# A change to a kernel

A Trainium2 kernel in raw Bass. Each change is traced through the code before it is run; then its result is given, and at the end why.

## The inputs

From the reference program:

~~~python
kernel_name = 'mk_prb_d1_jaxref_r8_61b6e7'
_drawn_inputs = setup_inputs
def setup_inputs(seed: int=0):
    np.random.seed(seed)
    _w = jnp.asarray
    def _L0_attn_setup():
        import jax, jax.numpy as jnp
        import numpy as np
        B, T, D_MODEL, N_HEADS = (2, 256, 128, 16)
        HEAD_DIM = D_MODEL // N_HEADS
        CODE_SIZE = HEAD_DIM // 4
        key = jax.random.key(seed)
        k1, k2, k3, k4 = jax.random.split(key, 4)
        x = jax.random.normal(k1, (B, T, D_MODEL), dtype=jnp.float32)
        w_qkv = jax.random.normal(k2, (3 * D_MODEL, D_MODEL), dtype=jnp.float32) / np.sqrt(D_MODEL)
        w_out = jax.random.normal(k3, (D_MODEL, D_MODEL), dtype=jnp.float32) / np.sqrt(D_MODEL)
        fc_code = jax.random.normal(k4, (1, N_HEADS, CODE_SIZE, HEAD_DIM), dtype=jnp.float32)
        return {'x': x, 'w_qkv': w_qkv, 'w_out': w_out, 'fc_code': fc_code}
    _L0_attn_in = _L0_attn_setup()
    def _L0_ffn_setup():
        import jax, jax.numpy as jnp
        import numpy as np
        BLOCK = 16
        _GRID = jnp.array([0.0, 0.5, 1.0, 1.5, 2.0, 3.0, 4.0, 6.0], dtype=jnp.float32)
        _MID = jnp.array([0.25, 0.75, 1.25, 1.75, 2.5, 3.5, 5.0], dtype=jnp.float32)
        def fp4_quant_dequant(x):
            shape = x.shape
            xb = x.reshape(shape[:-1] + (shape[-1] // BLOCK, BLOCK))
            scale = jnp.max(jnp.abs(xb), axis=-1, keepdims=True) / 6.0
            scale = jnp.maximum(scale, jnp.float32(1e-12))
            xn = xb / scale
            idx = jnp.searchsorted(_MID, jnp.abs(xn))
            q = _GRID[idx] * jnp.sign(xn) * scale
            return q.reshape(shape)
        def fp4_linear(x, w):
            xq = fp4_quant_dequant(x)
            wq = fp4_quant_dequant(w)
            return jnp.einsum('bsk,nk->bsn', xq, wq)
        key = jax.random.key(seed)
        k1, k2, k3, k4 = jax.random.split(key, 4)
        H, I = (128, 352)
        x = jax.random.normal(k1, (4, 512, H), dtype=jnp.float32)
        w_gate = jax.random.normal(k2, (I, H), dtype=jnp.float32) * 0.02
        w_up = jax.random.normal(k3, (I, H), dtype=jnp.float32) * 0.02
        w_down = jax.random.normal(k4, (H, I), dtype=jnp.float32) * 0.02
        return {'x': x, 'w_gate': w_gate, 'w_up': w_up, 'w_down': w_down}
    _L0_ffn_in = _L0_ffn_setup()
    _d = {'L0_attn_x': _L0_attn_in['x'], 'L0_attn_w_qkv': _L0_attn_in['w_qkv'], 'L0_attn_w_out': _L0_attn_in['w_out'], 'L0_attn_fc_code': _L0_attn_in['fc_code'], 'L0_ffn_w_gate': _L0_ffn_in['w_gate'], 'L0_ffn_w_up': _L0_ffn_in['w_up'], 'L0_ffn_w_down': _L0_ffn_in['w_down']}
    _x0 = _d['L0_attn_x']
    _d['L0_attn_x'] = jax.random.normal(jax.random.fold_in(jax.random.key(seed), 1), (8, 512, 128), dtype=_x0.dtype)
    del _x0
    return _d
def setup_inputs(seed=0):
    import zlib
    import numpy as np
    out = dict(_drawn_inputs(seed))
    spreads = {}
    factors = {'L0_ffn_w_gate': 5.653, 'L0_ffn_w_up': 5.495, 'L0_ffn_w_down': 5.518}
    for name, (base, spread) in spreads.items():
        noise = np.random.default_rng([zlib.crc32(name.encode()), seed]).standard_normal(out[name].shape)
        drawn = base * np.exp(spread * noise) if base else spread * noise
        out[name] = jnp.asarray(drawn.astype(out[name].dtype))
    for name, factor in factors.items():
        out[name] = (out[name] * factor).astype(out[name].dtype)
    return out
~~~

## The kernel

This version passes the check below. Parts that the changes do not touch are left out, as marked.

~~~python
import concourse.bass as bass
from concourse import mybir
from contextlib import ExitStack
P = 128
BATCHES, T, D = 8, 512, 128
TILES = T // P
HEADS, HEAD, CODE = 16, 8, 2
HC = HEADS * CODE
KV = CODE * D
ROW = KV + HC
FF = 352
BLOCK = 16
XB, HB = D // BLOCK, FF // BLOCK
CHUNKS = 3
FFP = CHUNKS * P
UNITS, PAIR = 2, 2
WB = (2 * FFP + FF) // BLOCK
LN_EPS, DEN_EPS, MIN_SCALE, GRID_MAX = 1e-5, 1e-9, 1e-12, 6.0
HEAD_SCALE = HEAD ** -0.5
OFFSET = float(2 ** 22 + 13 * 2 ** 14)
SLOPE = (0.19 * 2 ** 22) ** 0.5
SHADE = 1.0 + 2.0 ** -22
ACT_NORM = 2
DEPTH = 1
def block_kernel(nc, x, w_qkv, w_out_t, code_t, w_gate, w_up, w_down, out):
    f32, bf16 = mybir.dt.float32, mybir.dt.bfloat16
    ALU, ACT, AX = mybir.AluOpType, mybir.ActivationFunctionType, mybir.AxisListType
    x_v = x.rearrange("b (p j) d -> b p (j d)", j=TILES)
    out_v = out.rearrange("b (p j) d -> b p (j d)", j=TILES)
    with ExitStack() as ctx:
        def sb(name, shape, dt=f32):
            return ctx.enter_context(nc.sbuf_tensor(name, shape, dt))
        def sem(name):
            return ctx.enter_context(nc.semaphore(name))
        ident = sb("ident", [P, P])
        before = sb("before", [P, P])
        head_of = sb("head_of", [P, HEADS])
        ones = sb("ones", [HC, P])
# ... lines 39 to 42 left out
        wv_t = sb("wv_t", [P, D])
        wo_t = sb("wo_t", [P, D])
        wqk_t = sb("wqk_t", [P, 2 * HC])
        w_raw = sb("w_raw", [P, 2 * FFP + FF])
        w_y = sb("w_y", [P, 2 * FFP + FF])
        w_s = sb("w_s", [P, 2 * FFP + FF])
        w_sq = sb("w_sq", [P, 2 * FFP + FF], bf16)
        w_q = sb("w_q", [P, 2 * FFP + FF], bf16)
        w_dq = sb("w_dq", [P, 2 * FFP + FFP])
        w_max = sb("w_max", [P, WB])
        w_scale = sb("w_scale", [P, WB])
        w_shaded = sb("w_shaded", [P, WB])
        w_recip = sb("w_recip", [P, WB])
# ... lines 56 to 66 left out
        xn_t = sb("xn_t", [P, 2, T])
# ... lines 68 to 75 left out
        xq = sb("xq", [P, 2, T])
        xq_t = sb("xq_t", [P, 2, T])
        v_sb = sb("v_sb", [P, 2, T])
        k_max = sb("k_max", [P, HC])
        k_negmax = sb("k_negmax", [HC, 1])
        k_diag = sb("k_diag", [HC, HC])
        kv = sb("kv", [P, 2, TILES, ROW])
        q_max = sb("q_max", [P, TILES, HEADS])
# ... lines 84 to 96 left out
        h_scale = sb("h_scale", [P, UNITS, PAIR * HB])
# ... lines 98 to 101 left out
        qh = sb("qh", [P, UNITS, PAIR * FF], bf16)
        hq = sb("hq", [P, UNITS, PAIR, FFP])
        hq_t = sb("hq_t", [P, 2, FFP])
        out_sb = sb("out_sb", [P, 2, T])
        def bank(name):
            return ctx.enter_context(nc.psum_tensor(name, [P, 512], f32))
        gate_ps = bank("gate_ps")
        up_ps = bank("up_ps")
        t_ps = bank("t_ps")
        a_ps = bank("a_ps")
        hq_ps = bank("hq_ps")
        out_ps = bank("out_ps")
        u_ps = ctx.enter_context(nc.psum_tensor("u_ps", [P, 2, 512], f32))
        codes_in = sem("codes_in")
        ffn_in = sem("ffn_in")
        pads_zero = sem("pads_zero")
        ones_set = sem("ones_set")
        masks_half = sem("masks_half")
        consts_ready = sem("consts_ready")
        code_ready = sem("code_ready")
        wqk_done = sem("wqk_done")
        wqk_ready = sem("wqk_ready")
        wmax_ready = sem("wmax_ready")
        wscale_ready = sem("wscale_ready")
        wrecip_ready = sem("wrecip_ready")
        wy_ready = sem("wy_ready")
        wsq_ready = sem("wsq_ready")
        ws_ready = sem("ws_ready")
        wgrid_ready = sem("wgrid_ready")
        wdq_ready = sem("wdq_ready")
        wt_done = sem("wt_done")
        wg_ready = sem("wg_ready")
        wu_ready = sem("wu_ready")
        wd_ready = sem("wd_ready")
# ... lines 136 to 157 left out
        v_done = sem("v_done")
        v_ready = sem("v_ready")
        qk_done = sem("qk_done")
        qmax_ready = sem("qmax_ready")
        qshift_ready = sem("qshift_ready")
        qexp_ready = sem("qexp_ready")
        qsum_ready = sem("qsum_ready")
        kmax_ready = sem("kmax_ready")
# ... lines 166 to 168 left out
        k_shifted = sem("k_shifted")
# ... lines 170 to 196 left out
        hq_ready = [sem(f"hq_ready{i}") for i in range(UNITS)]
# ... lines 198 to 203 left out
        def blocks(ap, n):
            return ap.rearrange("p (b k) -> p b k", b=n)
        def spread(ap, n):
            return ap.unsqueeze(2).broadcast_to([P, n, BLOCK])
        def pair(ap):
            return ap.rearrange("p (t n) -> p t n", t=PAIR)
        def codes(ap, s):
            return ap[:, 0:2 * TILES * HC].rearrange("p (j s c) -> p s j c", j=TILES, s=2)[:, s]
        def heads(ap):
            return ap.rearrange("p j (h w) -> p j h w", w=HEAD)
        def widen(ap):
            return ap.unsqueeze(3).broadcast_to([P, TILES, HEADS, HEAD])
        @block.sync
        def _(sp):
            sp.dma_start(x_all[:, 0, :], x_v[0]).then_inc(x_in[0], 16)
            sp.dma_start(wqk_raw[:, :, :], w_qkv[0:2 * D, :].rearrange("(s p) k -> p s k", p=P)).then_inc(codes_in, 16)
            sp.dma_start(code_sb[:, :], code_t).then_inc(codes_in, 16)
            sp.wait_ge(pads_zero, 1)
            for n, w in enumerate((w_gate, w_up)):
                sp.dma_start(w_raw[:, n * FFP:n * FFP + 2 * P].rearrange("p (c k) -> p c k", c=2),
                             w[0:2 * P, :].rearrange("(c p) k -> p c k", p=P)).then_inc(ffn_in, 16)
                sp.dma_start(w_raw[0:FF - 2 * P, n * FFP + 2 * P:(n + 1) * FFP], w[2 * P:FF, :]).then_inc(ffn_in, 16)
            sp.dma_start(w_raw[:, 2 * FFP:], w_down).then_inc(ffn_in, 16)
            sp.dma_start(wv_t[:, :], w_qkv[2 * D:3 * D, :]).then_inc(codes_in, 16)
            sp.dma_start(wo_t[:, :], w_out_t).then_inc(ffn_in, 16)
            for b in range(1, BATCHES):
                sp.dma_start(x_all[:, b, :], x_v[b]).then_inc(x_in[b], 16)
            for b in range(BATCHES):
                sp.wait_ge(out_ready, b + 1)
                sp.dma_start(out_v[b], out_sb[:, b % 2, :]).then_inc(stored[b % 2], 16)
            for s in stored:
                sp.wait_ge(s, 16 * (BATCHES // 2))
        @block.gpsimd
        def _(pool):
# ... lines 238 to 253 left out
                                    base=HEAD - 1, pattern=[[HEAD, HEADS]], channel_multiplier=-1).then_inc(consts_ready, 1)
            for step in range(BATCHES + DEPTH):
                if step == 0:
                    pool.wait_ge(wrecip_ready, 1)
                    nc.gpsimd.tensor_tensor(blocks(w_y[:, :], WB), blocks(w_raw[:, :], WB), spread(w_recip[:, :], WB), ALU.mult).then_inc(wy_ready, 1)
                    pool.wait_ge(wgrid_ready, 1)
                    nc.gpsimd.tensor_tensor(blocks(w_dq[:, 0:2 * FFP + FF], WB), blocks(w_q[:, :], WB), spread(w_scale[:, :], WB), ALU.mult).then_inc(wdq_ready, 1)
                b = step - 1
                if 0 <= b < BATCHES:
                    pool.wait_ge(hrecip_ready[0], b + 1)
                    nc.gpsimd.tensor_tensor(blocks(yh[:, 0, :], PAIR * HB), blocks(h[:, 0, :], PAIR * HB), spread(h_recip[:, 0, :], PAIR * HB),
                                            ALU.mult).then_inc(yh_ready[0], 1)
                    pool.wait_ge(qh_ready[0], b + 1)
                    for t in range(PAIR):
                        last = nc.gpsimd.tensor_tensor(blocks(hq[:, 0, t, 0:FF], HB), blocks(qh[:, 0, t * FF:(t + 1) * FF], HB),
                                                       spread(h_scale[:, 0, t * HB:(t + 1) * HB], HB), ALU.mult)
                    last.then_inc(hq_ready[0], 1)
                    pool.wait_ge(hrecip_ready[1], b + 1)
                    nc.gpsimd.tensor_tensor(blocks(yh[:, 1, :], PAIR * HB), blocks(h[:, 1, :], PAIR * HB), spread(h_recip[:, 1, :], PAIR * HB),
                                            ALU.mult).then_inc(yh_ready[1], 1)
                    pool.wait_ge(qh_ready[1], b + 1)
                    for t in range(PAIR):
                        last = nc.gpsimd.tensor_tensor(blocks(hq[:, 1, t, 0:FF], HB), blocks(qh[:, 1, t * FF:(t + 1) * FF], HB),
                                                       spread(h_scale[:, 1, t * HB:(t + 1) * HB], HB), ALU.mult)
                    last.then_inc(hq_ready[1], 1)
                b = step
                if 0 <= b < BATCHES:
                    p = b % 2
                    pool.wait_ge(meanvar_ready, b + 1)
                    nc.gpsimd.tensor_scalar(var_eps[:, :], meanvar[:, p, :, 1], 1.0, LN_EPS, ALU.mult, ALU.add).then_inc(vareps_ready, 1)
                    pool.wait_ge(vareps_ready, b + 1)
# ... lines 285 to 309 left out
        def _(act):
            for step in range(BATCHES + DEPTH):
                if step == 0:
                    act.wait_ge(wqk_done, 1)
                    nc.scalar.activation(wqk_t[:, :], out_ps[:, 0:2 * HC], ACT.Copy).then_inc(wqk_ready, 1)
                    act.wait_ge(wy_ready, 1)
                    nc.scalar.activation(w_sq[:, :], w_y[:, :], ACT.Square, scale=SLOPE).then_inc(wsq_ready, 1)
                    act.wait_ge(wt_done, 1)
                    nc.scalar.activation(wg_t[:, :], gate_ps[:, 0:FF], ACT.Copy).then_inc(wg_ready, 1)
                    nc.scalar.activation(wu_t[:, :], up_ps[:, 0:FF], ACT.Copy).then_inc(wu_ready, 1)
                    nc.scalar.activation(wd_t[:, :], hq_ps[:, 0:FFP], ACT.Copy).then_inc(wd_ready, 1)
                b = step - 1
                if 0 <= b < BATCHES:
                    act.wait_ge(gate_done[0], b + 1)
                    nc.scalar.activation(silu[:, 0, :], gate_ps[:, 0:FF], ACT.Silu).then_inc(silu_ready[0], 1)
                    act.wait_ge(gate_done[1], b + 1)
                    nc.scalar.activation(silu[:, 1, :], gate_ps[:, 0:FF], ACT.Silu).then_inc(silu_ready[1], 1)
# ... lines 327 to 347 left out
                if 0 <= b < BATCHES:
# ... lines 349 to 363 left out
                    nc.scalar.activation(u_ps[:, 0, :], sqx[:, :], ACT.Identity, bias=OFFSET).then_inc(ux_ready, 1)
                    act.wait_ge(xqt_done, b + 1)
                    nc.scalar.activation(xq_t[:, p, :], t_ps[:, :], ACT.Copy).then_inc(xqt_ready, 1)
                    act.wait_ge(v_done, b + 1)
                    nc.scalar.activation(v_sb[:, p, :], a_ps[:, :], ACT.Copy).then_inc(v_ready, 1)
                    act.wait_ge(qshift_ready, b + 1)
                    nc.scalar.activation(q_exp[:, p, :, :], q_shift[:, :, :], ACT.Exp).then_inc(qexp_ready, 1)
                    act.wait_ge(k_shifted, b + 1)
                    nc.scalar.activation(kv[:, p, :, KV:ROW], a_ps[:, 0:TILES * HC].rearrange("p (j c) -> p j c", j=TILES), ACT.Exp).then_inc(kexp_ready, 1)
                    act.wait_ge(ot_done, b + 1)
                    nc.scalar.activation(o_t[:, p, :], t_ps[:, :], ACT.Copy).then_inc(ot_ready, 1)
        @block.vector
        def _(dve):
# ... lines 377 to 379 left out
            for step in range(BATCHES + DEPTH):
                if step == 0:
                    dve.wait_ge(consts_ready, 1)
                    dve.wait_ge(codes_in, 3 * 16)
                    for c in range(CODE):
                        last = nc.vector.tensor_scalar(code_bd[:, c, :], head_of[:, :], code_sb[:, c:c + 1], HEAD_SCALE, ALU.mult, ALU.mult)
                    last.then_inc(code_ready, 1)
                    dve.wait_ge(ffn_in, 6 * 16)
                    nc.vector.tensor_reduce(w_max[:, :], blocks(w_raw[:, :], WB), AX.X, ALU.max, apply_absolute_value=True).then_inc(wmax_ready, 1)
                    dve.wait_ge(wmax_ready, 1)
                    nc.vector.tensor_scalar(w_shaded[:, :], w_max[:, :], SHADE / GRID_MAX, SHADE * MIN_SCALE, ALU.mult, ALU.max)
                    nc.vector.tensor_scalar(w_scale[:, :], w_max[:, :], 1.0 / GRID_MAX, MIN_SCALE, ALU.mult, ALU.max).then_inc(wscale_ready, 1)
                    dve.wait_ge(wscale_ready, 1)
                    nc.vector.reciprocal(w_recip[:, :], w_shaded[:, :]).then_inc(wrecip_ready, 1)
                    dve.wait_ge(wsq_ready, 1)
                    nc.vector.scalar_tensor_tensor(out=w_s[:, :], in0=w_sq[:, :], scalar=OFFSET, in1=w_y[:, :], op0=ALU.add, op1=ALU.subtract).then_inc(ws_ready, 1)
                    dve.wait_ge(ws_ready, 1)
                    nc.vector.scalar_tensor_tensor(out=w_q[:, :], in0=w_sq[:, :], scalar=OFFSET, in1=w_s[:, :], op0=ALU.add, op1=ALU.subtract).then_inc(wgrid_ready, 1)
                b = step - 1
                if 0 <= b < BATCHES:
                    p = b % 2
# ... lines 401 to 437 left out
                if 0 <= b < BATCHES:
# ... lines 439 to 462 left out
                    dve.wait_ge(ux_ready, b + 1)
                    nc.vector.tensor_tensor(sx[:, :], u_ps[:, 0, :], yx[:, :], ALU.subtract).then_inc(sx_ready, 1)
                    dve.wait_ge(sx_ready, b + 1)
                    nc.vector.tensor_tensor(qx[:, :], u_ps[:, 0, :], sx[:, :], ALU.subtract).then_inc(qx_ready, 1)
                    dve.wait_ge(qk_done, b + 1)
                    nc.vector.tensor_reduce(q_max[:, :, :], codes(a_ps, 0).rearrange("p j (c h) -> p j h c", c=CODE), AX.X, ALU.max).then_inc(qmax_ready, 1)
                    dve.wait_ge(qmax_ready, b + 1)
                    nc.vector.tensor_tensor(q_shift[:, :, :].rearrange("p j (c h) -> p j c h", c=CODE),
                                            codes(a_ps, 0).rearrange("p j (c h) -> p j c h", c=CODE),
                                            q_max[:, :, :].unsqueeze(2).broadcast_to([P, TILES, CODE, HEADS]), ALU.subtract).then_inc(qshift_ready, 1)
                    dve.wait_ge(qexp_ready, b + 1)
                    nc.vector.tensor_tensor(q_sum[:, p, :, :], q_exp[:, p, :, 0:HEADS], q_exp[:, p, :, HEADS:HC], ALU.add).then_inc(qsum_ready, 1)
                    nc.vector.tensor_reduce(k_max[:, :], codes(a_ps, 1).rearrange("p j c -> p c j"), AX.X, ALU.max).then_inc(kmax_ready, 1)
                    dve.wait_ge(kmaxt_done, b + 1)
                    nc.vector.tensor_reduce(k_negmax[:, :], t_ps[0:HC, 0:P], AX.X, ALU.max, negate=True).then_inc(knegmax_ready, 1)
                    dve.wait_ge(base_done, b + 1)
                    nc.vector.tensor_tensor(kv[:, p, 0:2, :], kv[:, p, 0:2, :], a_ps[:, 0:ROW].unsqueeze(1).broadcast_to([P, 2, ROW]), ALU.add).then_inc(base_added, 1)
                    dve.wait_ge(running_3, b + 1)
                    for c in range(CODE):
# ... lines 482 to 492 left out
        def _(pe):
            pe.wait_ge(consts_ready, 1)
            for step in range(BATCHES + DEPTH):
                if step == 0:
                    pe.wait_ge(codes_in, 3 * 16)
                    pe.wait_ge(code_ready, 1)
                    for s in range(2):
                        last = nc.tensor.matmul(out_ps[:, s * HC:(s + 1) * HC], wqk_raw[:, s, :],
                                                code_bd[:, :, :].rearrange("p c h -> p (c h)"), start=True, stop=True)
                    last.then_inc(wqk_done, 1)
                    pe.wait_ge(wdq_ready, 1)
                    for n, to in enumerate((gate_ps, up_ps, hq_ps)):
                        for c in range(CHUNKS):
                            last = nc.tensor.transpose(to[:, c * P:(c + 1) * P], w_dq[:, n * FFP + c * P:n * FFP + (c + 1) * P], ident[:, :])
                    last.then_inc(wt_done, 1)
                b = step - 1
                if 0 <= b < BATCHES:
                    p = b % 2
                    nc.tensor.matmul(gate_ps[:, 0:FF], xq_t[:, p, 0:P], wg_t[:, :], start=True, stop=True).then_inc(gate_done[0], 1)
                    nc.tensor.matmul(up_ps[:, 0:FF], xq_t[:, p, 0:P], wu_t[:, :], start=True, stop=True).then_inc(up_done[0], 1)
                    pe.wait_ge(silu_ready[0], b + 1)
# ... lines 514 to 523 left out
                    nc.tensor.matmul(up_ps[:, 0:FF], xq_t[:, p, 3 * P:4 * P], wu_t[:, :], start=True, stop=True).then_inc(up_done[3], 1)
                    pe.wait_ge(hq_ready[0], b + 1)
                    for c in range(CHUNKS):
                        last = nc.tensor.transpose(hq_ps[:, c * P:(c + 1) * P], hq[:, 0, 0, c * P:(c + 1) * P], ident[:, :])
                    last.then_inc(hqt_done[0], 1)
                    pe.wait_ge(hqt_ready[0], b + 1)
                    to = out_ps[:, 0:P]
                    nc.tensor.matmul(to, o_t[:, p, 0:P], wo_t[:, :], start=True, stop=False)
                    for c in range(CHUNKS):
                        last = nc.tensor.matmul(to, hq_t[:, 0, c * P:(c + 1) * P], wd_t[:, c * P:(c + 1) * P], start=False, stop=(c == CHUNKS - 1))
                    last.then_inc(tile_done[0], 1)
                    for c in range(CHUNKS):
                        last = nc.tensor.transpose(hq_ps[:, c * P:(c + 1) * P], hq[:, 0, 1, c * P:(c + 1) * P], ident[:, :])
                    last.then_inc(hqt_done[1], 1)
                    pe.wait_ge(hqt_ready[1], b + 1)
                    to = out_ps[:, P:2 * P]
                    nc.tensor.matmul(to, o_t[:, p, P:2 * P], wo_t[:, :], start=True, stop=False)
                    for c in range(CHUNKS):
                        last = nc.tensor.matmul(to, hq_t[:, 1, c * P:(c + 1) * P], wd_t[:, c * P:(c + 1) * P], start=False, stop=(c == CHUNKS - 1))
                    last.then_inc(tile_done[1], 1)
                    pe.wait_ge(hq_ready[1], b + 1)
                    for c in range(CHUNKS):
                        last = nc.tensor.transpose(hq_ps[:, c * P:(c + 1) * P], hq[:, 1, 0, c * P:(c + 1) * P], ident[:, :])
                    last.then_inc(hqt_done[2], 1)
                    pe.wait_ge(hqt_ready[2], b + 1)
                    to = out_ps[:, 2 * P:3 * P]
                    nc.tensor.matmul(to, o_t[:, p, 2 * P:3 * P], wo_t[:, :], start=True, stop=False)
                    for c in range(CHUNKS):
                        last = nc.tensor.matmul(to, hq_t[:, 0, c * P:(c + 1) * P], wd_t[:, c * P:(c + 1) * P], start=False, stop=(c == CHUNKS - 1))
                    last.then_inc(tile_done[2], 1)
                    for c in range(CHUNKS):
                        last = nc.tensor.transpose(hq_ps[:, c * P:(c + 1) * P], hq[:, 1, 1, c * P:(c + 1) * P], ident[:, :])
                    last.then_inc(hqt_done[3], 1)
                    pe.wait_ge(hqt_ready[3], b + 1)
                    to = out_ps[:, 3 * P:4 * P]
                    nc.tensor.matmul(to, o_t[:, p, 3 * P:4 * P], wo_t[:, :], start=True, stop=False)
                    for c in range(CHUNKS):
# ... lines 561 to 563 left out
                if 0 <= b < BATCHES:
# ... lines 565 to 572 left out
                        last = nc.tensor.transpose(t_ps[:, j * P:(j + 1) * P], xq[:, p, j * P:(j + 1) * P], ident[:, :])
                    last.then_inc(xqt_done, 1)
                    if b == 0:
                        pe.wait_ge(codes_in, 3 * 16)
                    for j in range(TILES):
                        last = nc.tensor.matmul(a_ps[:, j * P:(j + 1) * P], xn_t[:, p, j * P:(j + 1) * P], wv_t[:, :], start=True, stop=True)
                    last.then_inc(v_done, 1)
                    pe.wait_ge(v_ready, b + 1)
                    for j in range(TILES):
                        last = nc.tensor.matmul(a_ps[:, 2 * j * HC:2 * (j + 1) * HC], xn_t[:, p, j * P:(j + 1) * P], wqk_t[:, :], start=True,
                                                stop=True)
                    last.then_inc(qk_done, 1)
                    pe.wait_ge(kmax_ready, b + 1)
                    nc.tensor.transpose(t_ps[0:HC, 0:P], k_max[:, :], ident[:, :]).then_inc(kmaxt_done, 1)
                    pe.wait_ge(kdiag_ready, b + 1)
                    for j in range(TILES):
                        nc.tensor.matmul(a_ps[:, j * HC:(j + 1) * HC], xn_t[:, p, j * P:(j + 1) * P], wqk_t[:, HC:2 * HC], start=True, stop=False)
                        last = nc.tensor.matmul(a_ps[:, j * HC:(j + 1) * HC], ones[:, :], k_diag[:, :], start=False, stop=True)
                    last.then_inc(k_shifted, 1)
                    pe.wait_ge(partial_3, b + 1)
                    for j in (1, 3):
                        last = nc.tensor.matmul(a_ps[:, 0:ROW], before[:, :], kv[:, p, j, :], start=(j == 1), stop=(j == 3))
# ... lines 595 to 601 left out
def kernel(**inputs):
# ... lines 603 to 605 left out
    w_qkv = np.asarray(inputs["L0_attn_w_qkv"])
    D_ = w_qkv.shape[1]
# ... lines 608 to 617 left out
    args = [nc.dram_tensor(n, a.shape, mybir.dt.from_np(a.dtype), kind="ExternalInput").ap() for n, a in arrays.items()]
    args.append(nc.dram_tensor("out_0", arrays["x"].shape, mybir.dt.float32, kind="ExternalOutput").ap())
# ... lines 620 to 623 left out
~~~

## The check

Each version is built for the chip and then run in the instruction-level simulator with its race detector on. The run must end, and the outputs must be finite and agree with the reference within bounds. A version can fail by a data race, a semaphore race, a deadlock, NaN or inf, wrong values, a read of memory that it has not written, or a refusal by the build. The simulator fills memory that was never written with NaN and refuses most reads of bytes that still belong to an earlier tile. The race detector takes semaphore waits and drains, with what follows from them, as order. Queue order serves between TensorE's matmuls and transposes, except in the row-tile case below; on another engine it does not order a compute instruction's write after an earlier compute instruction's read, whatever the distance. It also counts as data races, when nothing orders them, two engines on one PSUM bank and 32-partition quadrant, reads included; two matmuls from different row tiles of one tiling mode into one bank and quadrant; and two Pool instructions in which different Q7 cores both read or both write the same 16 partitions, the cores being counted from each operand's start partition. A wait on an engine's compute instruction covers its earlier compute instructions. Most reads of SBUF or PSUM bytes last written under another tensor's name are refused, padding included.

## Change 1, to the kernel above

~~~diff
--- before.py
+++ after.py
@@ -14,6 +14,7 @@
 CHUNKS = 3
 FFP = CHUNKS * P
 UNITS, PAIR = 2, 2
+WB_GATE = FFP // BLOCK
 WB = (2 * FFP + FF) // BLOCK
 LN_EPS, DEN_EPS, MIN_SCALE, GRID_MAX = 1e-5, 1e-9, 1e-12, 6.0
 HEAD_SCALE = HEAD ** -0.5
@@ -76,6 +77,7 @@
         xq = sb("xq", [P, 2, T])
         xq_t = sb("xq_t", [P, 2, T])
         v_sb = sb("v_sb", [P, 2, T])
+        k_sb = sb("k_sb", [P, 2, TILES, HC])
         k_max = sb("k_max", [P, HC])
         k_negmax = sb("k_negmax", [HC, 1])
         k_diag = sb("k_diag", [HC, HC])
@@ -113,7 +115,9 @@
         out_ps = bank("out_ps")
         u_ps = ctx.enter_context(nc.psum_tensor("u_ps", [P, 2, 512], f32))
         codes_in = sem("codes_in")
-        ffn_in = sem("ffn_in")
+        wv_in = sem("wv_in")
+        wo_in = sem("wo_in")
+        ffn_in = [sem("gate_in"), sem("up_in"), sem("down_in")]
         pads_zero = sem("pads_zero")
         ones_set = sem("ones_set")
         masks_half = sem("masks_half")
@@ -121,15 +125,15 @@
         code_ready = sem("code_ready")
         wqk_done = sem("wqk_done")
         wqk_ready = sem("wqk_ready")
-        wmax_ready = sem("wmax_ready")
-        wscale_ready = sem("wscale_ready")
-        wrecip_ready = sem("wrecip_ready")
-        wy_ready = sem("wy_ready")
-        wsq_ready = sem("wsq_ready")
-        ws_ready = sem("ws_ready")
-        wgrid_ready = sem("wgrid_ready")
-        wdq_ready = sem("wdq_ready")
-        wt_done = sem("wt_done")
+        wmax_ready = [sem(f"wmax_ready{i}") for i in range(3)]
+        wscale_ready = [sem(f"wscale_ready{i}") for i in range(3)]
+        wrecip_ready = [sem(f"wrecip_ready{i}") for i in range(3)]
+        wy_ready = [sem(f"wy_ready{i}") for i in range(3)]
+        wsq_ready = [sem(f"wsq_ready{i}") for i in range(3)]
+        ws_ready = [sem(f"ws_ready{i}") for i in range(3)]
+        wgrid_ready = [sem(f"wgrid_ready{i}") for i in range(3)]
+        wdq_ready = [sem(f"wdq_ready{i}") for i in range(3)]
+        wt_done = [sem(f"wt_done{i}") for i in range(3)]
         wg_ready = sem("wg_ready")
         wu_ready = sem("wu_ready")
         wd_ready = sem("wd_ready")
@@ -158,6 +162,7 @@
         v_done = sem("v_done")
         v_ready = sem("v_ready")
         qk_done = sem("qk_done")
+        k_ready = sem("k_ready")
         qmax_ready = sem("qmax_ready")
         qshift_ready = sem("qshift_ready")
         qexp_ready = sem("qexp_ready")
@@ -221,11 +226,11 @@
             sp.wait_ge(pads_zero, 1)
             for n, w in enumerate((w_gate, w_up)):
                 sp.dma_start(w_raw[:, n * FFP:n * FFP + 2 * P].rearrange("p (c k) -> p c k", c=2),
-                             w[0:2 * P, :].rearrange("(c p) k -> p c k", p=P)).then_inc(ffn_in, 16)
-                sp.dma_start(w_raw[0:FF - 2 * P, n * FFP + 2 * P:(n + 1) * FFP], w[2 * P:FF, :]).then_inc(ffn_in, 16)
-            sp.dma_start(w_raw[:, 2 * FFP:], w_down).then_inc(ffn_in, 16)
-            sp.dma_start(wv_t[:, :], w_qkv[2 * D:3 * D, :]).then_inc(codes_in, 16)
-            sp.dma_start(wo_t[:, :], w_out_t).then_inc(ffn_in, 16)
+                             w[0:2 * P, :].rearrange("(c p) k -> p c k", p=P)).then_inc(ffn_in[n], 16)
+                sp.dma_start(w_raw[0:FF - 2 * P, n * FFP + 2 * P:(n + 1) * FFP], w[2 * P:FF, :]).then_inc(ffn_in[n], 16)
+            sp.dma_start(wv_t[:, :], w_qkv[2 * D:3 * D, :]).then_inc(wv_in, 16)
+            sp.dma_start(w_raw[:, 2 * FFP:], w_down).then_inc(ffn_in[2], 16)
+            sp.dma_start(wo_t[:, :], w_out_t).then_inc(wo_in, 16)
             for b in range(1, BATCHES):
                 sp.dma_start(x_all[:, b, :], x_v[b]).then_inc(x_in[b], 16)
             for b in range(BATCHES):
@@ -254,28 +259,37 @@
                                     base=HEAD - 1, pattern=[[HEAD, HEADS]], channel_multiplier=-1).then_inc(consts_ready, 1)
             for step in range(BATCHES + DEPTH):
                 if step == 0:
-                    pool.wait_ge(wrecip_ready, 1)
-                    nc.gpsimd.tensor_tensor(blocks(w_y[:, :], WB), blocks(w_raw[:, :], WB), spread(w_recip[:, :], WB), ALU.mult).then_inc(wy_ready, 1)
-                    pool.wait_ge(wgrid_ready, 1)
-                    nc.gpsimd.tensor_tensor(blocks(w_dq[:, 0:2 * FFP + FF], WB), blocks(w_q[:, :], WB), spread(w_scale[:, :], WB), ALU.mult).then_inc(wdq_ready, 1)
+                    pool.wait_ge(ffn_in[0], 2 * 16)
+                    pool.wait_ge(wrecip_ready[0], 1)
+                    nc.gpsimd.tensor_tensor(blocks(w_y[:, 0:FFP], WB_GATE), blocks(w_raw[:, 0:FFP], WB_GATE), spread(w_recip[:, 0:WB_GATE], WB_GATE), ALU.mult).then_inc(wy_ready[0], 1)
+                    pool.wait_ge(wgrid_ready[0], 1)
+                    nc.gpsimd.tensor_tensor(blocks(w_dq[:, 0:FFP], WB_GATE), blocks(w_q[:, 0:FFP], WB_GATE), spread(w_scale[:, 0:WB_GATE], WB_GATE), ALU.mult).then_inc(wdq_ready[0], 1)
+                    pool.wait_ge(ffn_in[1], 2 * 16)
+                    pool.wait_ge(wrecip_ready[1], 1)
+                    nc.gpsimd.tensor_tensor(blocks(w_y[:, FFP:2 * FFP], WB_GATE), blocks(w_raw[:, FFP:2 * FFP], WB_GATE), spread(w_recip[:, WB_GATE:2 * WB_GATE], WB_GATE), ALU.mult).then_inc(wy_ready[1], 1)
+                    pool.wait_ge(wgrid_ready[1], 1)
+                    nc.gpsimd.tensor_tensor(blocks(w_dq[:, FFP:2 * FFP], WB_GATE), blocks(w_q[:, FFP:2 * FFP], WB_GATE), spread(w_scale[:, WB_GATE:2 * WB_GATE], WB_GATE), ALU.mult).then_inc(wdq_ready[1], 1)
+                    pool.wait_ge(ffn_in[2], 16)
+                    pool.wait_ge(wrecip_ready[2], 1)
+                    nc.gpsimd.tensor_tensor(blocks(w_y[:, 2 * FFP:2 * FFP + FF], HB), blocks(w_raw[:, 2 * FFP:2 * FFP + FF], HB), spread(w_recip[:, 2 * WB_GATE:WB], HB), ALU.mult).then_inc(wy_ready[2], 1)
+                    pool.wait_ge(wgrid_ready[2], 1)
+                    nc.gpsimd.tensor_tensor(blocks(w_dq[:, 2 * FFP:2 * FFP + FF], HB), blocks(w_q[:, 2 * FFP:2 * FFP + FF], HB), spread(w_scale[:, 2 * WB_GATE:WB], HB), ALU.mult).then_inc(wdq_ready[2], 1)
                 b = step - 1
                 if 0 <= b < BATCHES:
                     pool.wait_ge(hrecip_ready[0], b + 1)
                     nc.gpsimd.tensor_tensor(blocks(yh[:, 0, :], PAIR * HB), blocks(h[:, 0, :], PAIR * HB), spread(h_recip[:, 0, :], PAIR * HB),
                                             ALU.mult).then_inc(yh_ready[0], 1)
                     pool.wait_ge(qh_ready[0], b + 1)
-                    for t in range(PAIR):
-                        last = nc.gpsimd.tensor_tensor(blocks(hq[:, 0, t, 0:FF], HB), blocks(qh[:, 0, t * FF:(t + 1) * FF], HB),
-                                                       spread(h_scale[:, 0, t * HB:(t + 1) * HB], HB), ALU.mult)
-                    last.then_inc(hq_ready[0], 1)
+                    nc.gpsimd.tensor_tensor(hq[:, 0, :, 0:FF].rearrange("p t (b k) -> p t b k", k=BLOCK),
+                                            qh[:, 0, :].rearrange("p (t b k) -> p t b k", t=PAIR, k=BLOCK),
+                                            h_scale[:, 0, :].rearrange("p (t b) -> p t b", t=PAIR).unsqueeze(3).broadcast_to([P, PAIR, HB, BLOCK]), ALU.mult).then_inc(hq_ready[0], 1)
                     pool.wait_ge(hrecip_ready[1], b + 1)
                     nc.gpsimd.tensor_tensor(blocks(yh[:, 1, :], PAIR * HB), blocks(h[:, 1, :], PAIR * HB), spread(h_recip[:, 1, :], PAIR * HB),
                                             ALU.mult).then_inc(yh_ready[1], 1)
                     pool.wait_ge(qh_ready[1], b + 1)
-                    for t in range(PAIR):
-                        last = nc.gpsimd.tensor_tensor(blocks(hq[:, 1, t, 0:FF], HB), blocks(qh[:, 1, t * FF:(t + 1) * FF], HB),
-                                                       spread(h_scale[:, 1, t * HB:(t + 1) * HB], HB), ALU.mult)
-                    last.then_inc(hq_ready[1], 1)
+                    nc.gpsimd.tensor_tensor(hq[:, 1, :, 0:FF].rearrange("p t (b k) -> p t b k", k=BLOCK),
+                                            qh[:, 1, :].rearrange("p (t b k) -> p t b k", t=PAIR, k=BLOCK),
+                                            h_scale[:, 1, :].rearrange("p (t b) -> p t b", t=PAIR).unsqueeze(3).broadcast_to([P, PAIR, HB, BLOCK]), ALU.mult).then_inc(hq_ready[1], 1)
                 b = step
                 if 0 <= b < BATCHES:
                     p = b % 2
@@ -312,11 +326,17 @@
                 if step == 0:
                     act.wait_ge(wqk_done, 1)
                     nc.scalar.activation(wqk_t[:, :], out_ps[:, 0:2 * HC], ACT.Copy).then_inc(wqk_ready, 1)
-                    act.wait_ge(wy_ready, 1)
-                    nc.scalar.activation(w_sq[:, :], w_y[:, :], ACT.Square, scale=SLOPE).then_inc(wsq_ready, 1)
-                    act.wait_ge(wt_done, 1)
+                    act.wait_ge(wy_ready[0], 1)
+                    nc.scalar.activation(w_sq[:, 0:FFP], w_y[:, 0:FFP], ACT.Square, scale=SLOPE).then_inc(wsq_ready[0], 1)
+                    act.wait_ge(wt_done[0], 1)
                     nc.scalar.activation(wg_t[:, :], gate_ps[:, 0:FF], ACT.Copy).then_inc(wg_ready, 1)
+                    act.wait_ge(wy_ready[1], 1)
+                    nc.scalar.activation(w_sq[:, FFP:2 * FFP], w_y[:, FFP:2 * FFP], ACT.Square, scale=SLOPE).then_inc(wsq_ready[1], 1)
+                    act.wait_ge(wt_done[1], 1)
                     nc.scalar.activation(wu_t[:, :], up_ps[:, 0:FF], ACT.Copy).then_inc(wu_ready, 1)
+                    act.wait_ge(wy_ready[2], 1)
+                    nc.scalar.activation(w_sq[:, 2 * FFP:2 * FFP + FF], w_y[:, 2 * FFP:2 * FFP + FF], ACT.Square, scale=SLOPE).then_inc(wsq_ready[2], 1)
+                    act.wait_ge(wt_done[2], 1)
                     nc.scalar.activation(wd_t[:, :], hq_ps[:, 0:FFP], ACT.Copy).then_inc(wd_ready, 1)
                 b = step - 1
                 if 0 <= b < BATCHES:
@@ -366,6 +386,8 @@
                     nc.scalar.activation(xq_t[:, p, :], t_ps[:, :], ACT.Copy).then_inc(xqt_ready, 1)
                     act.wait_ge(v_done, b + 1)
                     nc.scalar.activation(v_sb[:, p, :], a_ps[:, :], ACT.Copy).then_inc(v_ready, 1)
+                    act.wait_ge(qk_done, b + 1)
+                    nc.scalar.activation(k_sb[:, p, :, :], codes(a_ps, 1), ACT.Copy).then_inc(k_ready, 1)
                     act.wait_ge(qshift_ready, b + 1)
                     nc.scalar.activation(q_exp[:, p, :, :], q_shift[:, :, :], ACT.Exp).then_inc(qexp_ready, 1)
                     act.wait_ge(k_shifted, b + 1)
@@ -380,21 +402,43 @@
             for step in range(BATCHES + DEPTH):
                 if step == 0:
                     dve.wait_ge(consts_ready, 1)
-                    dve.wait_ge(codes_in, 3 * 16)
+                    dve.wait_ge(codes_in, 2 * 16)
                     for c in range(CODE):
                         last = nc.vector.tensor_scalar(code_bd[:, c, :], head_of[:, :], code_sb[:, c:c + 1], HEAD_SCALE, ALU.mult, ALU.mult)
                     last.then_inc(code_ready, 1)
-                    dve.wait_ge(ffn_in, 6 * 16)
-                    nc.vector.tensor_reduce(w_max[:, :], blocks(w_raw[:, :], WB), AX.X, ALU.max, apply_absolute_value=True).then_inc(wmax_ready, 1)
-                    dve.wait_ge(wmax_ready, 1)
-                    nc.vector.tensor_scalar(w_shaded[:, :], w_max[:, :], SHADE / GRID_MAX, SHADE * MIN_SCALE, ALU.mult, ALU.max)
-                    nc.vector.tensor_scalar(w_scale[:, :], w_max[:, :], 1.0 / GRID_MAX, MIN_SCALE, ALU.mult, ALU.max).then_inc(wscale_ready, 1)
-                    dve.wait_ge(wscale_ready, 1)
-                    nc.vector.reciprocal(w_recip[:, :], w_shaded[:, :]).then_inc(wrecip_ready, 1)
-                    dve.wait_ge(wsq_ready, 1)
-                    nc.vector.scalar_tensor_tensor(out=w_s[:, :], in0=w_sq[:, :], scalar=OFFSET, in1=w_y[:, :], op0=ALU.add, op1=ALU.subtract).then_inc(ws_ready, 1)
-                    dve.wait_ge(ws_ready, 1)
-                    nc.vector.scalar_tensor_tensor(out=w_q[:, :], in0=w_sq[:, :], scalar=OFFSET, in1=w_s[:, :], op0=ALU.add, op1=ALU.subtract).then_inc(wgrid_ready, 1)
+                    dve.wait_ge(ffn_in[0], 2 * 16)
+                    nc.vector.tensor_reduce(w_max[:, 0:WB_GATE], blocks(w_raw[:, 0:FFP], WB_GATE), AX.X, ALU.max, apply_absolute_value=True).then_inc(wmax_ready[0], 1)
+                    dve.wait_ge(wmax_ready[0], 1)
+                    nc.vector.tensor_scalar(w_shaded[:, 0:WB_GATE], w_max[:, 0:WB_GATE], SHADE / GRID_MAX, SHADE * MIN_SCALE, ALU.mult, ALU.max)
+                    nc.vector.tensor_scalar(w_scale[:, 0:WB_GATE], w_max[:, 0:WB_GATE], 1.0 / GRID_MAX, MIN_SCALE, ALU.mult, ALU.max).then_inc(wscale_ready[0], 1)
+                    dve.wait_ge(wscale_ready[0], 1)
+                    nc.vector.reciprocal(w_recip[:, 0:WB_GATE], w_shaded[:, 0:WB_GATE]).then_inc(wrecip_ready[0], 1)
+                    dve.wait_ge(wsq_ready[0], 1)
+                    nc.vector.scalar_tensor_tensor(out=w_s[:, 0:FFP], in0=w_sq[:, 0:FFP], scalar=OFFSET, in1=w_y[:, 0:FFP], op0=ALU.add, op1=ALU.subtract).then_inc(ws_ready[0], 1)
+                    dve.wait_ge(ws_ready[0], 1)
+                    nc.vector.scalar_tensor_tensor(out=w_q[:, 0:FFP], in0=w_sq[:, 0:FFP], scalar=OFFSET, in1=w_s[:, 0:FFP], op0=ALU.add, op1=ALU.subtract).then_inc(wgrid_ready[0], 1)
+                    dve.wait_ge(ffn_in[1], 2 * 16)
+                    nc.vector.tensor_reduce(w_max[:, WB_GATE:2 * WB_GATE], blocks(w_raw[:, FFP:2 * FFP], WB_GATE), AX.X, ALU.max, apply_absolute_value=True).then_inc(wmax_ready[1], 1)
+                    dve.wait_ge(wmax_ready[1], 1)
+                    nc.vector.tensor_scalar(w_shaded[:, WB_GATE:2 * WB_GATE], w_max[:, WB_GATE:2 * WB_GATE], SHADE / GRID_MAX, SHADE * MIN_SCALE, ALU.mult, ALU.max)
+                    nc.vector.tensor_scalar(w_scale[:, WB_GATE:2 * WB_GATE], w_max[:, WB_GATE:2 * WB_GATE], 1.0 / GRID_MAX, MIN_SCALE, ALU.mult, ALU.max).then_inc(wscale_ready[1], 1)
+                    dve.wait_ge(wscale_ready[1], 1)
+                    nc.vector.reciprocal(w_recip[:, WB_GATE:2 * WB_GATE], w_shaded[:, WB_GATE:2 * WB_GATE]).then_inc(wrecip_ready[1], 1)
+                    dve.wait_ge(wsq_ready[1], 1)
+                    nc.vector.scalar_tensor_tensor(out=w_s[:, FFP:2 * FFP], in0=w_sq[:, FFP:2 * FFP], scalar=OFFSET, in1=w_y[:, FFP:2 * FFP], op0=ALU.add, op1=ALU.subtract).then_inc(ws_ready[1], 1)
+                    dve.wait_ge(ws_ready[1], 1)
+                    nc.vector.scalar_tensor_tensor(out=w_q[:, FFP:2 * FFP], in0=w_sq[:, FFP:2 * FFP], scalar=OFFSET, in1=w_s[:, FFP:2 * FFP], op0=ALU.add, op1=ALU.subtract).then_inc(wgrid_ready[1], 1)
+                    dve.wait_ge(ffn_in[2], 16)
+                    nc.vector.tensor_reduce(w_max[:, 2 * WB_GATE:WB], blocks(w_raw[:, 2 * FFP:2 * FFP + FF], HB), AX.X, ALU.max, apply_absolute_value=True).then_inc(wmax_ready[2], 1)
+                    dve.wait_ge(wmax_ready[2], 1)
+                    nc.vector.tensor_scalar(w_shaded[:, 2 * WB_GATE:WB], w_max[:, 2 * WB_GATE:WB], SHADE / GRID_MAX, SHADE * MIN_SCALE, ALU.mult, ALU.max)
+                    nc.vector.tensor_scalar(w_scale[:, 2 * WB_GATE:WB], w_max[:, 2 * WB_GATE:WB], 1.0 / GRID_MAX, MIN_SCALE, ALU.mult, ALU.max).then_inc(wscale_ready[2], 1)
+                    dve.wait_ge(wscale_ready[2], 1)
+                    nc.vector.reciprocal(w_recip[:, 2 * WB_GATE:WB], w_shaded[:, 2 * WB_GATE:WB]).then_inc(wrecip_ready[2], 1)
+                    dve.wait_ge(wsq_ready[2], 1)
+                    nc.vector.scalar_tensor_tensor(out=w_s[:, 2 * FFP:2 * FFP + FF], in0=w_sq[:, 2 * FFP:2 * FFP + FF], scalar=OFFSET, in1=w_y[:, 2 * FFP:2 * FFP + FF], op0=ALU.add, op1=ALU.subtract).then_inc(ws_ready[2], 1)
+                    dve.wait_ge(ws_ready[2], 1)
+                    nc.vector.scalar_tensor_tensor(out=w_q[:, 2 * FFP:2 * FFP + FF], in0=w_sq[:, 2 * FFP:2 * FFP + FF], scalar=OFFSET, in1=w_s[:, 2 * FFP:2 * FFP + FF], op0=ALU.add, op1=ALU.subtract).then_inc(wgrid_ready[2], 1)
                 b = step - 1
                 if 0 <= b < BATCHES:
                     p = b % 2
@@ -472,7 +516,7 @@
                                             q_max[:, :, :].unsqueeze(2).broadcast_to([P, TILES, CODE, HEADS]), ALU.subtract).then_inc(qshift_ready, 1)
                     dve.wait_ge(qexp_ready, b + 1)
                     nc.vector.tensor_tensor(q_sum[:, p, :, :], q_exp[:, p, :, 0:HEADS], q_exp[:, p, :, HEADS:HC], ALU.add).then_inc(qsum_ready, 1)
-                    nc.vector.tensor_reduce(k_max[:, :], codes(a_ps, 1).rearrange("p j c -> p c j"), AX.X, ALU.max).then_inc(kmax_ready, 1)
+                    nc.vector.tensor_reduce(k_max[:, :], k_sb[:, p, :, :].rearrange("p j c -> p c j"), AX.X, ALU.max).then_inc(kmax_ready, 1)
                     dve.wait_ge(kmaxt_done, b + 1)
                     nc.vector.tensor_reduce(k_negmax[:, :], t_ps[0:HC, 0:P], AX.X, ALU.max, negate=True).then_inc(knegmax_ready, 1)
                     dve.wait_ge(base_done, b + 1)
@@ -494,17 +538,24 @@
             pe.wait_ge(consts_ready, 1)
             for step in range(BATCHES + DEPTH):
                 if step == 0:
-                    pe.wait_ge(codes_in, 3 * 16)
+                    pe.wait_ge(codes_in, 2 * 16)
                     pe.wait_ge(code_ready, 1)
                     for s in range(2):
                         last = nc.tensor.matmul(out_ps[:, s * HC:(s + 1) * HC], wqk_raw[:, s, :],
                                                 code_bd[:, :, :].rearrange("p c h -> p (c h)"), start=True, stop=True)
                     last.then_inc(wqk_done, 1)
-                    pe.wait_ge(wdq_ready, 1)
-                    for n, to in enumerate((gate_ps, up_ps, hq_ps)):
-                        for c in range(CHUNKS):
-                            last = nc.tensor.transpose(to[:, c * P:(c + 1) * P], w_dq[:, n * FFP + c * P:n * FFP + (c + 1) * P], ident[:, :])
-                    last.then_inc(wt_done, 1)
+                    pe.wait_ge(wdq_ready[0], 1)
+                    for c in range(CHUNKS):
+                        last = nc.tensor.transpose(gate_ps[:, c * P:(c + 1) * P], w_dq[:, c * P:(c + 1) * P], ident[:, :])
+                    last.then_inc(wt_done[0], 1)
+                    pe.wait_ge(wdq_ready[1], 1)
+                    for c in range(CHUNKS):
+                        last = nc.tensor.transpose(up_ps[:, c * P:(c + 1) * P], w_dq[:, FFP + c * P:FFP + (c + 1) * P], ident[:, :])
+                    last.then_inc(wt_done[1], 1)
+                    pe.wait_ge(wdq_ready[2], 1)
+                    for c in range(CHUNKS):
+                        last = nc.tensor.transpose(hq_ps[:, c * P:(c + 1) * P], w_dq[:, 2 * FFP + c * P:2 * FFP + (c + 1) * P], ident[:, :])
+                    last.then_inc(wt_done[2], 1)
                 b = step - 1
                 if 0 <= b < BATCHES:
                     p = b % 2
@@ -526,6 +577,8 @@
                     for c in range(CHUNKS):
                         last = nc.tensor.transpose(hq_ps[:, c * P:(c + 1) * P], hq[:, 0, 0, c * P:(c + 1) * P], ident[:, :])
                     last.then_inc(hqt_done[0], 1)
+                    if b == 0:
+                        pe.wait_ge(wo_in, 16)
                     pe.wait_ge(hqt_ready[0], b + 1)
                     to = out_ps[:, 0:P]
                     nc.tensor.matmul(to, o_t[:, p, 0:P], wo_t[:, :], start=True, stop=False)
@@ -535,6 +588,8 @@
                     for c in range(CHUNKS):
                         last = nc.tensor.transpose(hq_ps[:, c * P:(c + 1) * P], hq[:, 0, 1, c * P:(c + 1) * P], ident[:, :])
                     last.then_inc(hqt_done[1], 1)
+                    if b == 0:
+                        pe.wait_ge(wo_in, 16)
                     pe.wait_ge(hqt_ready[1], b + 1)
                     to = out_ps[:, P:2 * P]
                     nc.tensor.matmul(to, o_t[:, p, P:2 * P], wo_t[:, :], start=True, stop=False)
@@ -545,6 +600,8 @@
                     for c in range(CHUNKS):
                         last = nc.tensor.transpose(hq_ps[:, c * P:(c + 1) * P], hq[:, 1, 0, c * P:(c + 1) * P], ident[:, :])
                     last.then_inc(hqt_done[2], 1)
+                    if b == 0:
+                        pe.wait_ge(wo_in, 16)
                     pe.wait_ge(hqt_ready[2], b + 1)
                     to = out_ps[:, 2 * P:3 * P]
                     nc.tensor.matmul(to, o_t[:, p, 2 * P:3 * P], wo_t[:, :], start=True, stop=False)
@@ -554,6 +611,8 @@
                     for c in range(CHUNKS):
                         last = nc.tensor.transpose(hq_ps[:, c * P:(c + 1) * P], hq[:, 1, 1, c * P:(c + 1) * P], ident[:, :])
                     last.then_inc(hqt_done[3], 1)
+                    if b == 0:
+                        pe.wait_ge(wo_in, 16)
                     pe.wait_ge(hqt_ready[3], b + 1)
                     to = out_ps[:, 3 * P:4 * P]
                     nc.tensor.matmul(to, o_t[:, p, 3 * P:4 * P], wo_t[:, :], start=True, stop=False)
@@ -573,7 +632,7 @@
                         last = nc.tensor.transpose(t_ps[:, j * P:(j + 1) * P], xq[:, p, j * P:(j + 1) * P], ident[:, :])
                     last.then_inc(xqt_done, 1)
                     if b == 0:
-                        pe.wait_ge(codes_in, 3 * 16)
+                        pe.wait_ge(wv_in, 16)
                     for j in range(TILES):
                         last = nc.tensor.matmul(a_ps[:, j * P:(j + 1) * P], xn_t[:, p, j * P:(j + 1) * P], wv_t[:, :], start=True, stop=True)
                     last.then_inc(v_done, 1)
@@ -585,10 +644,8 @@
                     pe.wait_ge(kmax_ready, b + 1)
                     nc.tensor.transpose(t_ps[0:HC, 0:P], k_max[:, :], ident[:, :]).then_inc(kmaxt_done, 1)
                     pe.wait_ge(kdiag_ready, b + 1)
-                    for j in range(TILES):
-                        nc.tensor.matmul(a_ps[:, j * HC:(j + 1) * HC], xn_t[:, p, j * P:(j + 1) * P], wqk_t[:, HC:2 * HC], start=True, stop=False)
-                        last = nc.tensor.matmul(a_ps[:, j * HC:(j + 1) * HC], ones[:, :], k_diag[:, :], start=False, stop=True)
-                    last.then_inc(k_shifted, 1)
+                    nc.tensor.matmul(a_ps[:, 0:TILES * HC], ones[:, :], k_diag[:, :].unsqueeze(1).broadcast_to([HC, TILES, HC]), start=True, stop=False)
+                    nc.tensor.matmul(a_ps[:, 0:TILES * HC], ident[:, :], k_sb[:, p, :, :].rearrange("p j c -> p (j c)"), start=False, stop=True).then_inc(k_shifted, 1)
                     pe.wait_ge(partial_3, b + 1)
                     for j in (1, 3):
                         last = nc.tensor.matmul(a_ps[:, 0:ROW], before[:, :], kv[:, p, j, :], start=(j == 1), stop=(j == 3))
~~~

### Trace

1. The hunks in order:
- `WB_GATE = FFP // BLOCK` is 384/16 = 24. `WB` is (768+352)/16 = 70.
- `k_sb` is [128, 2, 4, 32] f32, 1 KiB per partition.
- `ffn_in` becomes three semaphores, and `wv_in` and `wo_in` are split off. Nine weight semaphores become lists of three, and `k_ready` is new.
- SP increments the split semaphores, and the `wv_t` load moves ahead of `w_down`.
- Pool, ACT and DVE weight preparation runs in three column ranges: 0:384, 384:768 and 768:1120, and PE's transposes in three parts to match.
- The Pool `hq` products become one instruction per unit.
- ACT copies `codes(a_ps, 1)` to `k_sb`, and DVE takes `k_max` from `k_sb`.
- PE gains `wo_in` and `wv_in` waits, and the shifted keys come from two matmuls into `a_ps[:, 0:128]`.

2. DMA counts. `codes_in` now has two DMAs, `wqk_raw` and `code_sb`, and its waiters ask for `2 * 16`. `ffn_in[0]` and `ffn_in[1]` have two each and are waited at 32. `ffn_in[2]`, `wv_in` and `wo_in` have one each and are waited at 16. Every wait asks for the full total of its semaphore, so no partial count from another DMA can meet it. This is the Trainium skill's rule in "DMA: Bandwidth & Descriptors": only the full increment means the data landed.

3. Who still needs the removed waits? `wv_t` is read by the `v_done` matmuls, which at b = 0 follow `pe.wait_ge(wv_in, 16)`. `wo_t` is read first by `nc.tensor.matmul(to, o_t[:, p, 0:P], wo_t[:, :], ...)`, after `pe.wait_ge(wo_in, 16)`. `code_sb` and `wqk_raw` are covered by 32. All these readers remain ordered.

4. Weight ranges. Gate blocks are 0:24, up blocks 24:48 and down blocks 48:70, which is 22 = `HB`. Their columns are 384, 384 and 352 wide, and 24·16 = 384 and 22·16 = 352. The SP writes to `w_raw` follow `pads_zero`, so a wait on `ffn_in[n]` carries the padding's order with it. The padding writes themselves are in left-out lines (partly left out: kernel). The third PE transpose reads `w_dq` columns 768:1152. Columns 1120:1152 were not written by the old product either, so their filling lies in left-out lines too, untouched by the diff.

5. Can the three-part chain deadlock? In part 0, DVE raises `wrecip_ready[0]`, Pool raises `wy_ready[0]`, ACT raises `wsq_ready[0]`, DVE raises `ws_ready[0]` and `wgrid_ready[0]`, Pool raises `wdq_ready[0]`, PE raises `wt_done[0]`, and ACT copies `wg_t`. Meanwhile DVE starts part 1 on `ffn_in[1]`. ACT's `wy_ready[1]` depends on DVE and Pool, neither of which waits on ACT's `wg_ready` here. Part 2 repeats the pattern with [2]. At the front, PE needs `code_ready` from DVE, and ACT needs `wqk_done`. The cycle question closes with all queues advancing.

6. Same-engine DVE hazards. `w_shaded` is written without an increment, but the following `w_scale` increments `wscale_ready[n]`, which is waited before `reciprocal`; a wait on an engine's compute instruction covers its earlier compute instructions. Pool's `w_dq` product reads `w_scale`, covered by `wgrid_ready[n]`, a later DVE increment.

7. The merged `hq` product. Output `hq[:, 0, :, 0:FF]` is [128, 2, 352], viewed as [128, 2, 22, 16]. `qh[:, 0, :]` has 704 elements, also [2, 22, 16]. The scale has 44 elements as [2, 22], broadcast over 16. There are three free dimensions, the count the printed `q_shift` subtract uses. Each element receives the scale it had before, and each Q7 core keeps its own partitions. The next consumer still waits `hq_ready[u]`.

8. The new key shift. For tile j, the columns are j·32 to j·32+31. The first matmul writes `ones`ᵀ·`k_diag`, repeated over four tiles by the zero step, with `start=True`. The second adds identityᵀ·`k_sb`, the keys themselves. Both cover the same 128 columns and partitions, so the accumulation is whole, and the value equals the old one. The moving view has free shape [4, 32] against an output of 128; the sizes match, though the Trainium skill does not say how the builder compares the shapes.

9. `k_sb` order. DVE's `tensor_reduce` into `k_max` has no wait on `k_ready`. It follows `dve.wait_ge(qexp_ready, b + 1)`, which ACT increments on the Exp that is issued after the `k_sb` copy. That covers the copy. PE reads `k_sb` after `kmax_ready` and `kdiag_ready`, so the copy is behind those too. Slot reuse at b+2 follows two batches of these waits. SBUF ordering closes.

10. `a_ps` accesses around the copy. At b = 0, PE's last code matmul raises `qk_done` to 1. ACT runs:
`act.wait_ge(qk_done, b + 1)`
`nc.scalar.activation(k_sb[:, p, :, :], codes(a_ps, 1), ACT.Copy).then_inc(k_ready, 1)`
DVE runs:
`dve.wait_ge(qk_done, b + 1)`
`nc.vector.tensor_reduce(q_max[:, :, :], codes(a_ps, 0)..., AX.X, ALU.max).then_inc(qmax_ready, 1)`
Both read `a_ps`, one 2 KiB bank, on all 128 partitions. The columns interleave: tile 0 has queries at 0:32 and keys at 32:64. Disjoint columns do not help: the "PSUM — Partial Sum Buffer" page of the Trainium skill says that a ScalarE read and a VectorE read of one bank and quadrant collide, even on disjoint columns.

11. Does anything order the two? ACT's preceding wait is `v_done`, earlier than `qk_done`. Its next wait, `qshift_ready`, comes after the copy. DVE's wait before the reduce is `qk_done`; the next, `qmax_ready`, is its own. No printed DVE line waits `k_ready`. DVE first learns of the copy at `qexp_ready`, after both the `q_max` reduce and the `q_shift` subtract, which also reads `codes(a_ps, 0)`. All lines between wait and access are printed on both sides. The pair is therefore unordered, at b = 0 (count 1), b = 4 (count 5) and b = 7 (count 8) alike.

12. Did the old code have this pair? There the keys' reduce was on DVE after `qexp_ready`, and ACT's next touch of `a_ps` was the Exp after `k_shifted`. The collision is new with the ACT copy.

13. Weighing. Weight preparation, DMA counts, the `hq` merge and the key-shift arithmetic hold on the printed lines. The ACT copy and the DVE reads of `a_ps` both start from `qk_done` with no order between them, and the check counts reads of one bank by two engines. This holds on every schedule, from the first batch. A builder objection to the [4, 32] moving view is a lesser possibility. The forecast is a data race on the `a_ps` bank.

Verdict before the run: it fails with a data race (chance of passing: 4 in 100).

### Result

The version failed with a data race.

~~~text
PsumBankConflict: PSUM bank conflict (core 0): Activation READ(a_ps) and the earlier DVE READ(a_ps) both use PSUM bank 3, partitions 0-31, and nothing orders them: the earlier instruction is DVE instruction #40 and engine Activation is only synchronized with DVE instructions through #39.
Prior Instruction I-845 : DVE TensorReduce wait:S[qk_done]>=1 out=[dt.float32@q_max_set:[[64, 128], [1, 64]]] in=[dt.float32@a_ps_set:[[512, 128], [64, 4], [1, 16], [16, 2]]] op=AluOpType.max axis=AxisListType.X  update:S[qmax_ready]++1
Current Instruction I-402 : ACT Activation wait:S[qk_done]>=1 out=[dt.float32@k_sb_set:[[256, 128], [1, 128]]] in=[dt.float32@a_ps_set+32:[[512, 128], [64, 4], [1, 32]], 0, 1, 0] func=ActivationFunctionType.Copy  update:S[k_ready]++1
~~~

## Trying a fix

Steps 10 and 11 found this fault. The current instruction is ACT's `k_sb` copy; the earlier one, DVE instruction #40, is the `q_max` reduce with `wait:S[qk_done]>=1`. ACT's known order reaches only #39, so both reads of `a_ps`, bank 3, partitions 0-31, are unordered at b = 0.

~~~diff
--- before.py
+++ after.py
@@ -510,4 +510,5 @@
                     nc.vector.tensor_tensor(qx[:, :], u_ps[:, 0, :], sx[:, :], ALU.subtract).then_inc(qx_ready, 1)
                     dve.wait_ge(qk_done, b + 1)
+                    dve.wait_ge(k_ready, b + 1)
                     nc.vector.tensor_reduce(q_max[:, :, :], codes(a_ps, 0).rearrange("p j (c h) -> p j h c", c=CODE), AX.X, ALU.max).then_inc(qmax_ready, 1)
                     dve.wait_ge(qmax_ready, b + 1)
~~~

`k_ready` reaches b + 1 when the ACT copy finishes, so the `q_max` reduce and the `q_shift` subtract both follow it. The copy waits only for `qk_done`, after ACT has already raised `v_ready`, so no cycle arises, and one increment per batch meets the count. PE's next write still follows `kmax_ready`. The remaining risk is a hidden second fault: the broadcast `k_diag` matmul view or the merged `hq` product. Chance of passing: 86 in 100.

The patched version passed the check.

The pass confirms that `k_ready` closes the pair without a deadlock, and that the two faults feared before this run did not appear; the patched version was not run on a chip. This is a cure: the one wait orders both the `q_max` reduce and the `q_shift` subtract after the copy. It gives up only the unsafe overlap on the bank. Moving the copy below ACT's `qshift_ready` wait would also order them, but no run tested that.

## Why change 1 failed

The deciding rule is in the check and on the Trainium skill's page "PSUM — Partial Sum Buffer": two engines on one bank and quadrant need an order, reads included. Before the change, DVE alone read the codes from `a_ps`, and ACT next read the bank behind `k_shifted`. A chip would be harmed when the reads overlap: the page measured `PSUM_COLLISION` and wrong data for ScalarE and VectorE reads. This kernel on a chip: not run.

The trace in hindsight. The forecast was right. Steps 10 and 11 decided it, and both hold; so does step 12, which found the pair new. Recounted: 24, 24 and 22 weight blocks sum to `WB` = 70, `k_sb` takes 2·4·32·4 = 1024 bytes per partition, and the waits of 32 on `codes_in`, `ffn_in[0]` and `ffn_in[1]`, and of 16 on `ffn_in[2]`, `wv_in` and `wo_in`, match the DMAs.

Step 8 left open whether the builder takes the `[4, 32]` moving view. The patched version keeps that matmul and passed, which settles it. Step 4 rested on left-out lines for the padding of `w_raw` and `w_dq`; the patch leaves those ranges alone, and the pass bears the step out. Step 13 kept the builder's objection to that view only as a lesser possibility; no second fault showed.

To carry over. When a change adds a ScalarE copy out of a PSUM bank, look for any VectorE access to the same bank and quadrant that no wait orders against the copy, such as one released by the same semaphore. Disjoint columns and two reads still need an order.
